# A change to a kernel

A Trainium2 kernel in Tile for eight cores. Each change is traced through the code before it is run; then its result is given, and at the end why.

## The inputs

From the reference program:

~~~python
kernel_name = 'mk_decoder_postln_d1_seqx_r4_565eb8'
~~~

The reference program's inputs, by name, type and shape, before any split over the cores:

~~~text
x: bfloat16 [8, 512, 256]
ctx_1024: bfloat16 [8, 512, 256]
L0_attn_Wq: bfloat16 [256, 256]
L0_attn_bq: bfloat16 [256]
L0_attn_Wk: bfloat16 [256, 64]
L0_attn_bk: bfloat16 [64]
L0_attn_Wv: bfloat16 [256, 64]
L0_attn_bv: bfloat16 [64]
L0_attn_Wo: bfloat16 [256, 256]
L0_attn_bo: bfloat16 [256]
L0_xattn_W_Q: bfloat16 [16, 256, 64]
L0_xattn_W_K: bfloat16 [16, 256, 64]
L0_xattn_W_V: bfloat16 [16, 256, 64]
L0_xattn_W_O: bfloat16 [16, 64, 256]
L0_xattn_b_Q: bfloat16 [16, 64]
L0_xattn_b_K: bfloat16 [16, 64]
L0_xattn_b_V: bfloat16 [16, 64]
L0_xattn_b_O: bfloat16 [256]
L0_ffn_gate_w: bfloat16 [256, 64]
L0_ffn_shared_gate_w: bfloat16 [256, 1]
L0_ffn_shared_gate_up_w: bfloat16 [256, 1024]
L0_ffn_shared_down_w: bfloat16 [512, 256]
L0_ffn_expert_gate_up_w: bfloat16 [64, 256, 256]
L0_ffn_expert_down_w: bfloat16 [64, 128, 256]
~~~

## The kernel

This version passes the check below. Parts that the changes do not touch are left out, as marked.

~~~python
import numpy as np
import concourse.bass as bass
from concourse import mybir
from concourse.libnrt import PhysicalAddress
from concourse.replica_groups import get_dma_mask_from_physical, logical_to_physical_core_id
BF = mybir.dt.bfloat16
F32 = mybir.dt.float32
I32 = mybir.dt.int32
FP = mybir.dt.float16
AF = mybir.ActivationFunctionType
ALU = mybir.AluOpType
AX = mybir.AxisListType.X
GROUPS = [list(range(8))]
MAGIC = 12582912.0
_ALL = ("core_a", "core_b", "hbm")
DUMP = None
def input_shard_spec():
    return {
        "x": (_ALL, None, None),
        "ctx_1024": (_ALL, None, None),
        "L0_ffn_expert_gate_up_w": (_ALL, None, None),
        "L0_ffn_expert_down_w": (_ALL, None, None),
    }
def to_first(logical, rank):
    me = logical_to_physical_core_id(logical, 0)
    there = logical_to_physical_core_id(logical - logical % 8 + rank, 0)
    return there, get_dma_mask_from_physical(me, there)
def _constants():
# ... lines 29 to 37 left out
    dmask = (p[:, None] % 8 == np.arange(8)[None, :]).astype(np.float32)
# ... lines 39 to 41 left out
    pcol = p[:, None].astype(np.float32)
    parts = dict(ident=ident, neg4k=neg4k, negge=negge, ones=ones, dmask=dmask, lomask=lomask,
                 iolo=np.broadcast_to(iolo, (128, 128)), iohi=np.broadcast_to(iohi, (128, 64)))
    parts32 = dict(reset=reset.reshape(128, 256), e128=np.broadcast_to(e128, (128, 256)), own=own, pcol=pcol,
                   ident=ident)
    return parts, parts32
def kernel(tc, ins, outs):
    nc = tc.nc
    import ml_dtypes
    from contextlib import ExitStack
    V, S, G, T, SY = nc.vector, nc.scalar, nc.gpsimd, nc.tensor, nc.sync
    out = outs[0]
    I = lambda n: ins[n]
    with ExitStack() as es:
        cp = es.enter_context(tc.tile_pool(name="const", bufs=1))
        wk = es.enter_context(tc.tile_pool(name="work", bufs=2))
        att = ExitStack()
        apool = att.enter_context(tc.tile_pool(name="attn", bufs=1))
        cur = {"p": apool}
        keep = {"wS", "sgl", "x2r", "x2b", "x2T", "gw", "sgu", "sdn", "egu", "edn", "zeros", "nhalf", "k16", "k32", "io", "eps", "dmf"}
        pp = att.enter_context(tc.tile_pool(name="probs", bufs=6))
        ps = es.enter_context(tc.tile_pool(name="ps_s", bufs=2, space=bass.MemoryType.PSUM))
        pa = es.enter_context(tc.tile_pool(name="ps_a", bufs=2, space=bass.MemoryType.PSUM))
        pm = es.enter_context(tc.tile_pool(name="ps_m", bufs=2, space=bass.MemoryType.PSUM))
        dr = es.enter_context(tc.tile_pool(name="dram", bufs=1, space=bass.MemoryType.DRAM))
        def ct(name, shape, dt=BF):
            return (cp if name in keep else cur["p"]).tile(shape, dt, name=name)
        def load(name, shape, src, dt=BF, eng=None):
            t = ct(name, shape, dt)
            (eng or SY).dma_start(out=t[:], in_=src)
            return t
        def dump(name, ap):
            if DUMP is not None:
                DUMP(nc, name, ap)
# ... lines 76 to 86 left out
        S.dma_start(out=k16[:, 0:128], in_=d16[:, 0:128])
# ... lines 88 to 90 left out
        V.memset(warm[:], 0.0)
        S.activation(out=warm[:], in_=warm[:], func=AF.Exp)
        wq = load("wq", [128, 2, 256], I("L0_attn_Wq")[:, :].rearrange("(a p) n -> p a n", p=128))
        wkk = load("wkk", [128, 2, 64], I("L0_attn_Wk")[:, :].rearrange("(a p) n -> p a n", p=128), eng=S)
        wv = load("wv", [128, 2, 64], I("L0_attn_Wv")[:, :].rearrange("(a p) n -> p a n", p=128), eng=S)
        K16, o = {}, 0
        for k, v in c16.items():
            K16[k] = k16[:, o:o + v.shape[1]]
            o += v.shape[1]
        K32, o = {}, 0
        for k, v in c32.items():
            K32[k] = k32[:, o:o + v.shape[1]]
            o += v.shape[1]
        ident = K16["ident"]
        br = ct("br", [32, 128])
        G.memset(br[:], 0.0)
        G.dma_start(out=br[0:4, :].rearrange("g (h c) -> g h c", c=32)[:, :, 0:16],
                    in_=I("L0_attn_bq")[:].rearrange("(h g d) -> g h d", h=4, g=4))
        G.dma_start(out=br[4:5, :].rearrange("g (h c) -> g h c", c=32)[:, :, 0:16],
                    in_=I("L0_attn_bk")[:].rearrange("(g h d) -> g h d", g=1, h=4))
# ... lines 111 to 119 left out
        KT = ct("KT", [128, 16, 512])
        S.dma_start(out=br2[0:8, :], in_=I("L0_xattn_b_Q")[:, :].rearrange("(a b) e -> a (b e)", b=2))
        S.dma_start(out=br2[8:16, :], in_=I("L0_xattn_b_K")[:, :].rearrange("(a b) e -> a (b e)", b=2))
        c_sb = load("c_sb", [128, 4, 256], I("ctx_1024")[:, :, :].rearrange("o (i p) h -> p (o i) h", p=128))
        bo = load("bo", [128, 256], I("L0_attn_bo")[:].partition_broadcast(128), eng=G)
        WK = ct("WK", [128, 2, 16, 64])
# ... lines 126 to 128 left out
        WV = ct("WV", [128, 2, 16, 64])
# ... lines 130 to 132 left out
        WQ = ct("WQ", [128, 2, 16, 64])
# ... lines 134 to 137 left out
        WO = load("WO", [128, 8, 256], I("L0_xattn_W_O")[:, :, :].rearrange("(a b) e d -> (b e) a d", b=2))
        bO = load("bO", [128, 256], I("L0_xattn_b_O")[:].partition_broadcast(128), eng=G)
        gw = ct("gw", [128, 2, 65])
        SY.dma_start(out=gw[:, :, 0:64], in_=I("L0_ffn_gate_w")[:, :].rearrange("(a p) n -> p a n", p=128))
        with nc.allow_non_contiguous_dma(reason="256 elements"):
            SY.dma_start(out=gw[:, :, 64:65], in_=I("L0_ffn_shared_gate_w")[:, :].rearrange("(a p) n -> p a n", p=128))
        sgu = load("sgu", [128, 2, 1024], I("L0_ffn_shared_gate_up_w")[:, :].rearrange("(a p) n -> p a n", p=128))
        sdn = load("sdn", [128, 4, 256], I("L0_ffn_shared_down_w")[:, :].rearrange("(a p) n -> p a n", p=128))
        SY.dma_start(out=k32[:], in_=d32[:, :])
# ... lines 147 to 149 left out
        ydram = dr.tile([4096, 256], BF, name="ydram")
        xtab = dr.tile([4096, 256], BF, name="xtab")
# ... lines 152 to 159 left out
        def ln_stats(src, name):
            st = wk.tile([128, 6], F32, name=name + "_st")
            V.bn_stats(out=st[:], in_=src)
            mv = wk.tile([128, 2], F32, name=name + "_mv")
            V.bn_aggr(out=mv[:], in_=st[:])
            ve = wk.tile([128, 1], F32, name=name + "_ve")
            V.tensor_scalar(out=ve[:], in0=mv[:, 1:2], scalar1=1e-5, scalar2=None, op0=ALU.add)
            rs = wk.tile([128, 1], F32, name=name + "_rs")
            G.tensor_tensor(out=rs[:], in0=ve[:], in1=nhalf[:, 0:1], op=ALU.pow)
            return mv, rs
        def ln_apply(dst, src, mv, rs):
            V.tensor_scalar(out=dst, in0=src, scalar1=mv[:, 0:1], scalar2=rs[:], op0=ALU.subtract, op1=ALU.mult)
        def layernorm(src, dsts, name):
            mv, rs = ln_stats(src, name)
            for d in dsts:
                ln_apply(d, src, mv, rs)
# ... lines 176 to 185 left out
        VA = ct("VA", [128, 4, 16, 65])
        V.memset(VA[:, :, :, 64:65], 1.0)
        QT = ct("QT", [128, 8, 512])
        Z2 = ct("Z2", [128, 4, 16, 64])
        x2r = ct("x2r", [128, 4, 256], F32)
        x2b = ct("x2b", [128, 4, 256])
        x2T = ct("x2T", [128, 2, 512])
        rl = ct("rl", [128, 2, 4, 16, 1], F32)
        def transpose_in(src, dst, a, pool, act=False):
            t = pool.tile([128, 512], BF, name="m")
            for i in range(4):
                T.transpose(t[:, i * 128:(i + 1) * 128], src[:, i, a * 128:(a + 1) * 128], ident)
            if act:
                S.activation(out=dst[:, a, :], in_=t[:], func=AF.Copy)
            else:
                V.tensor_copy(out=dst[:, a, :], in_=t[:])
        def bias2():
            t = pm.tile([128, 32], BF, name="m")
            T.transpose(t[:], br2[:], ident[0:32, 0:32])
            V.tensor_copy(out=bcol2[:], in_=t[:])
        def q1proj(g, hf, pool, act=False):
            t = pool.tile([128, 256], F32, name="m")
            for a in range(2):
                T.matmul(t[:], wqp[:, a, g, :, :], xT[:, a, hf * 256:(hf + 1) * 256], start=a == 0, stop=a == 1)
            o = qT[:, g, hf * 256:(hf + 1) * 256]
            if act:
                S.activation(out=o, in_=t[:], func=AF.Identity, bias=bcols[:, g:g + 1])
            else:
                V.tensor_scalar(out=o, in0=t[:], scalar1=bcols[:, g:g + 1], scalar2=None, op0=ALU.add)
        def v1proj():
            t = pm.tile([128, 4, 64], F32, name="m")
            for kb in range(4):
                for a in range(2):
                    T.matmul(t[:, kb, :], xT[:, a, kb * 128:(kb + 1) * 128], wv[:, a, :], start=a == 0, stop=a == 1)
            V.tensor_tensor(out=va[:, :, :, 0:16], in0=t[:].rearrange("p k (h d) -> p k h d", h=4),
                            in1=bv[:].rearrange("p (o h d) -> p o h d", o=1, h=4).to_broadcast([128, 4, 4, 16]), op=ALU.add)
        open_ = {}
        def kproj(hp, a, pool):
            if a == 0:
                open_["k", hp] = pool.tile([128, 512], F32, name="m")
            t = open_["k", hp]
            T.matmul(t[:], WK[:, a, 2 * hp:2 * hp + 2, :], cT[:, a, :], start=a == 0, stop=a == 1)
            if a == 1:
                kt = wk.tile([128, 512], BF, name="kt")
                V.tensor_scalar(out=kt[:], in0=t[:], scalar1=bcol2[:, 8 + hp:9 + hp], scalar2=None, op0=ALU.add)
                for h2 in range(2):
                    r = slice(64 * h2, 64 * h2 + 64)
                    G.tensor_copy(out=KT[r, 2 * hp + h2, :], in_=kt[r, :])
        def vproj(kb, hf, a, pool):
            if a == 0:
                open_["v", kb, hf] = pool.tile([128, 512], F32, name="m")
            t = open_["v", kb, hf]
            T.matmul(t[:], cT[:, a, kb * 128:(kb + 1) * 128], WV[:, a, 8 * hf:8 * hf + 8, :], start=a == 0, stop=a == 1)
            if a == 1:
                V.tensor_tensor(out=VA[:, kb, 8 * hf:8 * hf + 8, 0:64], in0=t[:].rearrange("p (h e) -> p h e", e=64),
                                in1=bV[:, hf * 512:(hf + 1) * 512].rearrange("p (h e) -> p h e", e=64), op=ALU.add)
        def qproj(q0, n, part, half, pool):
            m = 512 // n
            if half == 0:
                open_["q", q0, part] = pool.tile([128, m, n], F32, name="m")
            t = open_["q", q0, part]
            for j in range(half * m // 2, (half + 1) * m // 2):
                hp = part * m + j
                for a in range(2):
                    T.matmul(t[:, j, :], WQ[:, a, 2 * hp:2 * hp + 2, :], x1T[:, a, q0:q0 + n], start=a == 0, stop=a == 1)
            if half == 1:
                V.tensor_tensor(out=QT[:, part * m:part * m + m, q0:q0 + n], in0=t[:],
                                in1=bcol2[:, part * m:part * m + m].rearrange("p (j o) -> p j o", o=1).to_broadcast([128, m, n]), op=ALU.add)
        acc1 = {}
        class Step1:
            lag = 0
            def __init__(self, tiles, g, h0):
                self.tiles, self.g, self.h0 = tiles, g, h0
                self.nq, self.nh = 128 * len(tiles), 2 // len(tiles)
            def scores(self):
                q0 = self.tiles[0] * 128
                st = ps.tile([128, self.nh, 4, self.nq], F32, name="s")
                for h in range(self.nh):
                    for kb in range(4):
                        T.matmul(st[:, h, kb, :], kTp[:, self.h0 + h, kb * 128:(kb + 1) * 128], qT[:, self.g, q0:q0 + self.nq], start=True, stop=True)
                self.p = pp.tile([128, self.nh, 4, self.nq], BF, name="p")
                S.activation(out=self.p[:], in_=st[:], func=AF.Exp, scale=0.25, bias=shift[:])
            def values(self):
                if self.g == 0 and self.h0 == 0:
                    for i in self.tiles:
                        acc1[i] = pa.tile([128, 272], F32, name="acc")
                for h in range(self.nh):
                    c = (self.g * 4 + self.h0 + h) * 17
                    for n_, i in enumerate(self.tiles):
                        for kb in range(4):
                            T.matmul(acc1[i][:, c:c + 17], self.p[:, h, kb, n_ * 128:(n_ + 1) * 128], va[:, kb, self.h0 + h, :],
                                     start=kb == 0, stop=kb == 3)
        class Step2:
            lag = 1
            def __init__(self, tiles, hp):
                self.tiles, self.hp = tiles, hp
                self.base = tiles[0] * 128
                self.pieces, o = [], 0
                for kb in range(tiles[-1] + 1):
                    q0 = max(0, kb * 128 - self.base)
                    self.pieces.append((kb, q0, 128 * len(tiles) - q0, o))
                    o += 128 * len(tiles) - q0
                self.o = o
            def scores(self):
                st = ps.tile([128, 2, 512], F32, name="s")
                self.p = p = pp.tile([128, 2, 512], BF, name="p")
                for h2 in range(2):
                    for kb, q0, n, c in self.pieces:
                        T.matmul(st[:, h2, c:c + n], KT[:, 2 * self.hp + h2, kb * 128:(kb + 1) * 128],
                                 QT[:, self.hp, self.base + q0:self.base + q0 + n], start=True, stop=True)
                S.activation(out=p[:, :, 0:self.o], in_=st[:, :, 0:self.o], func=AF.Exp, scale=0.125, bias=shift[:])
                for kb, q0, n, c in self.pieces:
                    d = kb * 128 - self.base
# ... lines 299 to 302 left out
            def values(self):
                nt = len(self.tiles)
                per = 2 // nt
                if self.hp % per == 0:
                    acc1["c"] = pa.tile([128, nt, 2 * per, 65], F32, name="acc")
                acc = acc1["c"]
                for h2 in range(2):
                    hl = (self.hp % per) * 2 + h2
                    for n_, i in enumerate(self.tiles):
                        for kb, q0, n, c in self.pieces[:i + 1]:
                            b = c + n_ * 128 - q0
                            T.matmul(acc[:, n_, hl, :], self.p[:, h2, b:b + 128], VA[:, kb, 2 * self.hp + h2, :], start=kb == 0, stop=kb == i)
                if self.hp % per == per - 1:
                    h0 = 2 * (self.hp - per + 1)
                    t0 = self.tiles[0]
                    r = rl[:, 1, t0:t0 + nt, h0:h0 + 2 * per, :]
                    V.reciprocal(out=r, in_=acc[:, :, :, 64:65])
                    V.tensor_tensor(out=Z2[:, t0:t0 + nt, h0:h0 + 2 * per, :], in0=acc[:, :, :, 0:64],
                                    in1=r.to_broadcast([128, nt, 2 * per, 64]), op=ALU.mult)
        tmp = {}
        def sl(i):
            return slice(i * 128, (i + 1) * 128) if isinstance(i, int) else bass.ds(i * 128, 128)
        def kk(i):
            return i if isinstance(i, int) else "loop"
        def row(t, i):
            return t[:, i, :] if isinstance(i, int) else t[:, bass.ds(i, 1), :].rearrange("p o h -> p (o h)")
        def post1a(i):
            a3 = acc1[i][:].rearrange("p (h c) -> p h c", c=17)
            V.reciprocal(out=rl[:, 0, i], in_=a3[:, :, 16:17])
            z = wk.tile([128, 16, 16], BF, name="z1")
            V.tensor_tensor(out=z[:], in0=a3[:, :, 0:16], in1=rl[:, 0, i].to_broadcast([128, 16, 16]), op=ALU.mult)
            post1t(z, i)
        def post1t(z, i):
            zf = z[:].rearrange("p h d -> p (h d)")
            t = pm.tile([128, 2, 128], BF, name="m")
            for a in range(2):
                T.transpose(t[:, a, :], zf[:, a * 128:(a + 1) * 128], ident)
            tmp["zT", kk(i)] = wk.tile([128, 2, 128], BF, name="zT1")
            V.tensor_copy(out=tmp["zT", kk(i)][:], in_=t[:])
        def post1b(i):
            o_ = pm.tile([128, 256], F32, name="m")
            for a in range(2):
                T.matmul(o_[:], tmp["zT", kk(i)][:, a, :], wo[:, a, :], start=a == 0, stop=a == 1)
            pre = wk.tile([128, 256], F32, name="pre")
            V.tensor_tensor(out=pre[:], in0=o_[:], in1=row(xb, i), op=ALU.add)
            tmp["x", kk(i)] = wk.tile([128, 256], BF, name="x1b")
            layernorm(pre[:], [tmp["x", kk(i)][:], row(x1r, i)], "ln1")
            G.tensor_tensor(out=row(x1r, i), in0=row(x1r, i), in1=bO[:], op=ALU.add)
        def post1c(i):
            t = pm.tile([128, 2, 128], BF, name="m")
            for a in range(2):
                T.transpose(t[:, a, :], tmp["x", kk(i)][:, a * 128:(a + 1) * 128], ident)
            V.tensor_copy(out=x1T[:, :, sl(i)], in_=t[:])
        def post2a(i):
            post2t(Z2[:, i, :, :].rearrange("p h e -> p (h e)"), i)
        def post2t(zf, i):
            t = pm.tile([128, 8, 128], BF, name="m")
            for a in range(8):
                T.transpose(t[:, a, :], zf[:, a * 128:(a + 1) * 128], ident)
            tmp["zT", kk(i)] = wk.tile([128, 8, 128], BF, name="zT2")
            V.tensor_copy(out=tmp["zT", kk(i)][:], in_=t[:])
        def post2b(i):
            o_ = pm.tile([128, 256], F32, name="m")
            for a in range(8):
                T.matmul(o_[:], tmp["zT", kk(i)][:, a, :], WO[:, a, :], start=a == 0, stop=a == 7)
            pre = wk.tile([128, 256], F32, name="pre")
            V.tensor_tensor(out=pre[:], in0=o_[:], in1=row(x1r, i), op=ALU.add)
            tmp["pre", kk(i)] = pre[:], *ln_stats(pre[:], "ln1")
        def post2n(i):
            ln_apply(row(x2b, i), *tmp["pre", kk(i)])
        def post2r(i):
            ln_apply(row(x2r, i), *tmp["pre", kk(i)])
        z3T = ct("z3T", [128, 8, 128])
        def post2c(i, act=False):
            t = pm.tile([128, 2, 128], BF, name="m")
            for a in range(2):
                T.transpose(t[:, a, :], row(x2b, i)[:, a * 128:(a + 1) * 128], ident)
            if act:
                S.activation(out=x2T[:, :, sl(i)], in_=t[:], func=AF.Copy)
            else:
                V.tensor_copy(out=x2T[:, :, sl(i)], in_=t[:])
        wS = ct("wS", [128, 8, 4, 8])
        sgl = ct("sgl", [128, 4, 1], F32)
        def gate_l(i):
            lg = tmp["lg", kk(i)] = pm.tile([128, 65], F32, name="m")
            for a in range(2):
                T.matmul(lg[:], x2T[:, a, sl(i)], gw[:, a, :], start=a == 0, stop=a == 1)
        def gate_x(i):
            lg = tmp["lg", kk(i)]
            m8 = wk.tile([128, 8], F32, name="m8")
            V.max(out=m8[:], in_=lg[:, 0:64])
            nm = wk.tile([128, 1], F32, name="nm")
            V.tensor_scalar(out=nm[:], in0=m8[:, 0:1], scalar1=-1.0, scalar2=None, op0=ALU.mult)
            ex = wk.tile([128, 64], F32, name="ex")
            S.activation(out=ex[:], in_=lg[:, 0:64], func=AF.Exp, bias=nm[:])
            mk = wk.tile([128, 64], F32, name="mk")
            V.tensor_scalar(out=mk[:], in0=lg[:, 0:64], scalar1=m8[:, 7:8], scalar2=1.0, op0=ALU.is_ge, op1=ALU.subtract)
            S.activation(out=row(sgl, i), in_=lg[:, 64:65], func=AF.Copy)
            tmp["g", kk(i)] = ex, mk
        def gate_n(i):
            ex, mk = tmp["g", kk(i)]
            sm = wk.tile([128, 1], F32, name="sm")
            V.scalar_tensor_tensor(out=ex[:], in0=mk[:], scalar=1.0, in1=ex[:], op0=ALU.add, op1=ALU.mult, accum_out=sm[:])
            V.reciprocal(out=sm[:], in_=sm[:])
            w = wS[:, :, i, :] if isinstance(i, int) else wS[:, :, bass.ds(i, 1), :].rearrange("p s o e -> p (s o) e")
            V.scalar_tensor_tensor(out=w, in0=ex[:].rearrange("p (s e) -> p s e", s=8), scalar=sm[:],
                                   in1=mk[:].rearrange("p (s e) -> p s e", s=8), op0=ALU.mult, op1=ALU.add)
        def gate_a(i):
            gate_l(i)
            gate_x(i)
            gate_n(i)
        flag = ct("flag", [1, 1], I32)
        ok = ct("ok", [128, 128])
        def in_range(c0, c1):
            r = rl[:].rearrange("p a i h o -> p (a i h o)")[:, c0:c1]
            V.tensor_scalar(out=ok[:, c0:c1], in0=r, scalar1=1e-30, scalar2=None, op0=ALU.is_ge)
            V.scalar_tensor_tensor(out=ok[:, c0:c1], in0=r, scalar=1e25, in1=ok[:, c0:c1], op0=ALU.is_le, op1=ALU.mult)
        def count():
            cnt = wk.tile([128, 1], BF, name="cnt")
            with nc.allow_low_precision("whole numbers up to 128"):
                V.tensor_reduce(out=cnt[:], in_=ok[:], axis=AX, op=ALU.add)
            return cnt
        def check(cnt):
            t = pm.tile([1, 1], F32, name="m")
            T.matmul(t[:], cnt[:], K16["ones"][:, 0:1], start=True, stop=True)
            V.tensor_scalar(out=flag[:], in0=t[:], scalar1=16383.5, scalar2=None, op0=ALU.is_lt)
        def head_max(src, scale):
            mx = apool.tile([128, 1], F32, name="mx")
            V.tensor_reduce(out=mx[:], in_=src, axis=AX, op=ALU.max)
            V.tensor_scalar(out=mx[:], in0=mx[:], scalar1=-scale, scalar2=None, op0=ALU.mult)
            p = apool.tile([128, 512], BF, name="pf")
            S.activation(out=p[:], in_=src, func=AF.Exp, scale=scale, bias=mx[:])
            t = pm.tile([128, 4, 128], BF, name="m")
            for kb in range(4):
                T.transpose(t[:, kb, :], p[:, kb * 128:(kb + 1) * 128], ident)
            pT = apool.tile([128, 4, 128], BF, name="pT")
            V.tensor_copy(out=pT[:], in_=t[:])
            return pT
        def with_row_max(o3):
            zz = apool.tile([128, 16, 16], BF, name="zz")
            with tc.For_i(0, 4) as i:
                with tc.For_i(0, 16) as hd:
                    acc = pm.tile([128, 17], F32, name="m")
                    st = pa.tile([128, 512], F32, name="acc")
                    T.matmul(st[:], qT[:].rearrange("p g q -> p (g q)")[:, bass.ds((hd & 12) * 128 + i * 128, 128)], row(kTp, hd & 3), start=True, stop=True)
                    pT = head_max(st[:], 0.25)
                    for kb in range(4):
                        T.matmul(acc[:], pT[:, kb, :], row(va[:, kb], hd & 3), start=kb == 0, stop=kb == 3)
                    r = apool.tile([128, 1], F32, name="rf")
                    V.reciprocal(out=r[:], in_=acc[:, 16:17])
                    V.tensor_scalar(out=row(zz, hd), in0=acc[:, 0:16], scalar1=r[:], scalar2=None, op0=ALU.mult)
                post1t(zz, i)
                post1b(i)
                post1c(i)
            with tc.For_i(0, 8) as hp:
                t = pm.tile([128, 512], F32, name="m")
# ... lines 459 to 461 left out
            ki = apool.tile([128, 512], I32, name="ki")
            G.iota(ki[:], pattern=[[1, 512]], base=0, channel_multiplier=0)
            kf = apool.tile([128, 512], F32, name="kf")
            V.tensor_copy(out=kf[:], in_=ki[:])
            qi = apool.tile([128, 4], I32, name="qi")
            G.iota(qi[:], pattern=[[128, 4]], base=0, channel_multiplier=1)
            qf = apool.tile([128, 4], F32, name="qf")
            V.tensor_copy(out=qf[:], in_=qi[:])
            z2 = apool.tile([128, 16, 64], BF, name="z2")
            with tc.For_i(0, 4) as i:
                hide = apool.tile([128, 512], F32, name="hide")
                V.tensor_scalar(out=hide[:], in0=kf[:], scalar1=qf[:, bass.ds(i, 1)], scalar2=-3e38, op0=ALU.is_gt, op1=ALU.mult)
                with tc.For_i(0, 16) as hd:
                    acc = pm.tile([128, 65], F32, name="m")
                    st = pa.tile([128, 512], F32, name="acc")
                    T.matmul(st[:], QT[:].rearrange("p a q -> p (a q)")[:, bass.ds((hd & 14) * 256 + i * 128, 128)], row(KT, hd), start=True, stop=True)
                    sm_ = apool.tile([128, 512], F32, name="scf")
                    V.tensor_tensor(out=sm_[:], in0=st[:], in1=hide[:], op=ALU.add)
                    pT = head_max(sm_[:], 0.125)
                    for kb in range(4):
                        T.matmul(acc[:], pT[:, kb, :], row(VA[:, kb], hd), start=kb == 0, stop=kb == 3)
                    r = apool.tile([128, 1], F32, name="rf2")
                    V.reciprocal(out=r[:], in_=acc[:, 64:65])
                    V.tensor_scalar(out=row(z2, hd), in0=acc[:, 0:64], scalar1=r[:], scalar2=None, op0=ALU.mult)
                post2t(z2[:].rearrange("p h e -> p (h e)"), i)
                for a in range(8):
                    T.matmul(o3, tmp["zT", kk(i)][:, a, :], WO[:, a, :], start=a == 0, stop=a == 7)
                pre = wk.tile([128, 256], F32, name="pre")
                V.tensor_tensor(out=pre[:], in0=o3, in1=row(x1r, i), op=ALU.add)
                layernorm(pre[:], [row(x2b, i), row(x2r, i)], "ln1")
                post2c(i)
                gate_a(i)
        fill = {}
        def at(n, f, *a):
            fill.setdefault(n, []).append((f, a))
        at(0, q1proj, 1, 0, pm)
        at(1, q1proj, 2, 0, pm)
        at(2, q1proj, 3, 0, pm)
        at(2, transpose_in, c_sb, cT, 0, pm)
        at(3, transpose_in, c_sb, cT, 1, pm)
        at(3, bias2)
        for g in range(4):
            at(5 + 2 * g, q1proj, g, 1, pm)
        def halves(n, f, *a):
            at(n, f, *a, 0, pm)
            at(n + 1, f, *a, 1, pm)
        for i in range(6):
            halves(4 + 2 * i, kproj, i)
        halves(16, vproj, 0, 0)
        halves(18, vproj, 1, 0)
        for i in range(6, 8):
            halves(20 + 2 * i - 12, kproj, i)
        for i in range(4):
            halves(24 + 2 * i, qproj, 0, 256, i)
        halves(32, qproj, 256, 128, 0)
        halves(34, vproj, 0, 1)
        at(36, vproj, 1, 1, 0, pm)
        at(36, vproj, 1, 1, 1, pm)
        halves(37, qproj, 256, 128, 1)
        halves(39, vproj, 2, 0)
# ... lines 522 to 526 left out
        for i, (a_, b_, c_) in enumerate(((16, 18, 21), (17, 19, 22), (24, 26, 29), (32, 34, 37))):
            at(a_, post1a, i)
            at(b_, post1b, i)
            at(c_, post1c, i)
        for i, (a_, b_, c_) in enumerate(((43, 44, 47), (45, 46, 49), (50, 51, 55))):
            at(a_, post2a, i)
            at(b_, post2b, i)
            at(b_ if i < 2 else 54, post2n, i)
            if i < 2:
                at(b_, post2r, i)
            at(c_, post2c, i)
            if i == 2:
                at(52, in_range, 0, 112)
            if i < 2:
                at(c_ + 2, gate_a, i)
        steps = [Step1([0, 1], g, h) for g in range(4) for h in range(4)]
        steps += [Step1([i], g, h) for i in (2, 3) for g in range(4) for h in (0, 2)]
        steps += [Step2(tl, hp) for tl in ([0, 1], [2], [3]) for hp in range(8)]
        region = ExitStack()
        region.enter_context(tc.manual_schedule(engines={mybir.EngineType.PE}))
        if True:
            for a in range(2):
                V.tensor_copy(out=wqp[:, a, :, :, 0:16], in_=wq[:, a, :].rearrange("p (h g d) -> p g h d", h=4, g=4))
            V.tensor_copy(out=wkp[:, :, :, 0:16], in_=wkk[:].rearrange("p a (h d) -> p a h d", h=4))
            t = pa.tile([128, 32], BF, name="acc")
            transpose_in(x_sb, xT, 0, pm)
            transpose_in(x_sb, xT, 1, pm, True)
            T.transpose(t[:], br[:], ident[0:32, 0:32])
            V.tensor_copy(out=bcols[:], in_=t[:])
            tk = pa.tile([128, 512], F32, name="acc")
            for a in range(2):
                T.matmul(tk[:], wkp[:, a, :, :], xT[:, a, :], start=a == 0, stop=a == 1)
            def kpad(h):
                r = slice(32 * h, 32 * h + 32)
                V.tensor_scalar(out=kTp[r, h, :], in0=tk[r, :], scalar1=bcols[r, 4:5], scalar2=None, op0=ALU.add)
            kpad(0)
            q1proj(0, 0, pm, True)
            for h in range(1, 4):
                kpad(h)
            steps[0].scores()
            v1proj()
            steps[1].scores()
            for i in range(4):
                G.tensor_tensor(out=xb[:, i, :], in0=x_sb[:, i, :], in1=bo[:], op=ALU.add)
            io = ct("io", [128, 1024], mybir.dt.int16)
            G.iota(io[:], pattern=[[1, 1024]], base=128, channel_multiplier=0, allow_small_or_imprecise_dtypes=True)
            dmf = ct("dmf", [128, 8], FP)
            G.tensor_copy(out=dmf[:], in_=K16["dmask"])
            late = []
            tail = ExitStack()
            for n, s_ in enumerate(steps):
                if n + 2 < len(steps):
                    steps[n + 2].scores()
                if s_.lag:
                    late.append(s_)
                    if len(late) > 2:
                        late.pop(0).values()
                else:
                    s_.values()
                for f, a in fill.get(n, ()):
                    f(*a)
            tail.enter_context(tc.manual_schedule(engines={mybir.EngineType.DVE, mybir.EngineType.Activation, mybir.EngineType.Pool}))
            late[0].values()
            late[1].values()
            z3 = Z2[:, 3, :, :].rearrange("p h e -> p (h e)")
            def heads(a0, a1, pool, name):
                t = pool.tile([128, 8, 128], BF, name=name)
                for a in range(a0, a1):
                    T.transpose(t[:, a, :], z3[:, a * 128:(a + 1) * 128], ident)
                return t
            t = heads(0, 6, pm, "m")
            S.activation(out=z3T[:, 0:6, :], in_=t[:, 0:6, :], func=AF.Copy)
            in_range(112, 128)
            t = heads(6, 8, pa, "acc")
            o3 = ps.tile([128, 256], F32, name="s")[:]
            for a in range(6):
                T.matmul(o3, z3T[:, a, :], WO[:, a, :], start=a == 0, stop=False)
            V.tensor_copy(out=z3T[:, 6:8, :], in_=t[:, 6:8, :])
            cnt = count()
            check(cnt)
            for a in range(6, 8):
                T.matmul(o3, z3T[:, a, :], WO[:, a, :], start=False, stop=a == 7)
            post2r(2)
            bad = nc.values_load(flag[:], min_val=0, max_val=1, skip_runtime_bounds_check_because="the comparison writes 0 or 1")
            with tc.If(bad != 0, preferred_fallthrough_block=False):
                with_row_max(o3)
            pre = wk.tile([128, 256], F32, name="pre")
# ... lines 614 to 616 left out
            gate_x(2)
            ln_apply(x2b[:, 3, :], pre[:], mv, rs)
            post2c(3, True)
            gate_n(2)
            gate_l(3)
            ln_apply(x2r[:, 3, :], pre[:], mv, rs)
            gate_x(3)
            gate_n(3)
        dump("x2", x2r[:])
        att.close()
        cur["p"] = es.enter_context(tc.tile_pool(name="moe", bufs=1, reuse_waits="tile"))
        wb = ct("wb", [128, 32, 8])
        with tc.collective(replica_groups=GROUPS, shared_outs=[wb[:], xtab[:]], sems=2) as cc:
            n1 = cc.remote_dma_broadcast_einops(wb[:].rearrange("p (r i) e -> p r (i e)", r=8), wS[:].rearrange("p s i e -> p s (i e)"),
                                                 remote_sem=cc.sems[0], rearrange="R p S f -> S p R f")
            n2 = cc.remote_dma_broadcast_einops(xtab[:].rearrange("(r p i) h -> r p (i h)", r=8, p=128),
                                                x2b[:].rearrange("p i h -> p (i h)"), remote_sem=cc.sems[1], repeat="R p f -> S R p f")
            cc.wait_inc(cc.sems[0], n1, acquire=[wb[:]])
            cc.wait_inc(cc.sems[1], n2, acquire=[xtab[:]])
        act_s = ct("act_s", [128, 4, 512])
        def shared_up(f):
            st = ps.tile([128, 2, 512], F32, name="s")
            for u in range(2):
                for a in range(2):
                    T.matmul(st[:, u, :], sgu[:, a, u * 512 + f * 128:u * 512 + (f + 1) * 128], x2T[:, a, :], start=a == 0, stop=a == 1)
            sg = wk.tile([128, 512], F32, name="sg")
            S.activation(out=sg[:], in_=st[:, 0, :], func=AF.Tanh, scale=0.5)
            return f, st, sg
        def shared_gate(f, st, sg):
            shared_gate1(f, st, sg)
            shared_gate2(f, st, sg)
        def shared_gate1(f, st, sg):
            V.scalar_tensor_tensor(out=sg[:], in0=sg[:], scalar=1.0, in1=st[:, 0, :], op0=ALU.add, op1=ALU.mult)
        def shared_gate2(f, st, sg):
            V.tensor_tensor(out=act_s[:, f, :], in0=st[:, 1, :], in1=sg[:], op=ALU.mult)
        base = ct("base", [128, 4, 256], F32)
        sgs = ct("sgs", [128, 4, 1], F32)
        def shared_out():
            S.activation(out=sgs[:], in_=sgl[:], func=AF.Tanh, scale=0.5)
            V.tensor_scalar(out=sgs[:], in0=sgs[:], scalar1=1.0, scalar2=0.25, op0=ALU.add, op1=ALU.mult)
            for i in range(4):
                t = pm.tile([128, 256], F32, name="m")
                for f in range(4):
                    T.matmul(t[:], act_s[:, f, i * 128:(i + 1) * 128], sdn[:, f, :], start=f == 0, stop=f == 3)
                V.scalar_tensor_tensor(out=base[:, i, :], in0=t[:], scalar=sgs[:, i, :], in1=x2r[:, i, :], op0=ALU.mult, op1=ALU.add)
        late = [shared_up(0), shared_up(1)]
        shared_gate1(*late[0])
        mask = ct("mask", [128, 8, 32])
        V.tensor_scalar(out=mask[:], in0=wb[:].rearrange("p q e -> p e q"), scalar1=0.0, scalar2=None, op0=ALU.is_ge)
        shared_gate2(*late.pop(0))
        mflat = mask[:].rearrange("p e q -> p (e q)")
        cu = pm.tile([128, 2, 256], F32, name="m")
        T.matmul(cu[:, 0, :], K16["ones"], mflat, start=True, stop=True)
        T.matmul(cu[:, 1, :], K16["negge"], mflat, start=True, stop=False)
        T.matmul(cu[:, 1, :], K16["neg4k"], mflat, start=False, stop=True)
        late.append(shared_up(2))
        sc = ct("sc", [128, 256], F32)
        V.tensor_tensor_scan(out=sc[:], data0=K32["reset"], data1=cu[:, 0, :], initial=0.0, op0=ALU.mult, op1=ALU.add)
        pos = ct("pos", [128, 8, 32], F32)
        pf = pos[:].rearrange("p e q -> p (e q)")
        V.scalar_tensor_tensor(out=pf, in0=cu[:, 1, :], scalar=4088.5, in1=sc[:], op0=ALU.add, op1=ALU.add)
        key = ct("key", [128, 8, 32], F32)
        kf = key[:].rearrange("p e q -> p (e q)")
        G.tensor_tensor(out=kf, in0=K32["e128"], in1=pf, op=ALU.subtract)
        hb = ct("hb", [128, 32, 8], FP)
        V.tensor_scalar(out=hb[:], in0=pos[:].rearrange("p e q -> p q e"), scalar1=16 * MAGIC, scalar2=16 * MAGIC, op0=ALU.add, op1=ALU.subtract)
        lob = ct("lob", [128, 32, 8], FP)
        V.scalar_tensor_tensor(out=lob[:], in0=pos[:].rearrange("p e q -> p q e"), scalar=7.5, in1=hb[:], op0=ALU.add, op1=ALU.subtract)
        L = ct("L", [128, 32], F32)
        ohl = ct("ohl", [128, 32, 16, 8], FP)
        oh = ct("oh", [128, 32, 8, 8], FP)
        rhs = ct("rhs", [128, 3, 32, 64], FP)
        ix = pm.tile([128, 3, 8, 8], F32, name="m")
        NQ = 8
        hv = ct("hv", [128, 32, 8], FP)
        def hot_hi(qs):
            V.tensor_tensor(out=oh[:, qs], in0=hb[:, qs].rearrange("p q (o e) -> p q o e", o=1).to_broadcast([128, NQ, 8, 8]),
                            in1=K16["iohi"].rearrange("p (o l e) -> p o l e", o=1, l=8).to_broadcast([128, NQ, 8, 8]), op=ALU.is_equal)
            S.activation(out=rhs[:, 0, qs].rearrange("p q f -> p (q f)"), in_=oh[:, qs].rearrange("p q l e -> p (q l e)"),
                         func=AF.Copy, scale=K32["pcol"])
        hot_hi(slice(0, NQ))
        V.scalar_tensor_tensor(out=kf, in0=pf, scalar=120.5, in1=kf, op0=ALU.is_lt, op1=ALU.mult)
        V.tensor_reduce(out=L[:], in_=key[:].rearrange("p e q -> p q e"), axis=AX, op=ALU.max)
        V.tensor_scalar(out=hv[:], in0=L[:].rearrange("p (q o) -> p q o", o=1).to_broadcast([128, 32, 8]),
                        scalar1=-1.0, scalar2=2176.0, op0=ALU.mult, op1=ALU.add)
        for q0 in range(0, 32, NQ):
# ... lines 703 to 707 left out
            V.tensor_tensor(out=rhs[:, 1, qs].rearrange("p q (l e) -> p q l e", l=8), in0=oh[:, qs],
                            in1=wb[:, qs].rearrange("p q (o e) -> p q o e", o=1).to_broadcast([128, NQ, 8, 8]), op=ALU.mult)
            V.tensor_tensor(out=ohl[:, qs], in0=lob[:, qs].rearrange("p q (o e) -> p q o e", o=1).to_broadcast([128, NQ, 16, 8]),
                            in1=K16["iolo"].rearrange("p (o l e) -> p o l e", o=1, l=16).to_broadcast([128, NQ, 16, 8]), op=ALU.is_equal)
            for q in range(q0, q0 + NQ):
                T.matmul(ix[:].rearrange("p v l e -> p v (l e)"), ohl[:, q], rhs[:, :, q, :], start=q == 0, stop=q == 31)
        below = ct("below", [128, 8, 32])
        V.tensor_scalar(out=below[:].rearrange("p e q -> p (e q)"), in0=sc[:], scalar1=K32["pcol"], scalar2=None, op0=ALU.is_le)
        rr = ct("rr", [128, 8, 1], F32)
        V.tensor_reduce(out=rr[:], in_=below[:], axis=AX, op=ALU.add)
        rt = ct("rt", [128, 8], F32)
        tf = rr[:].rearrange("p e o -> p (e o)")
        V.tensor_scalar(out=tf, in0=tf, scalar1=31.0, scalar2=None, op0=ALU.min)
        V.tensor_scalar(out=rt[:], in0=tf, scalar1=-1.5, scalar2=0.25, op0=ALU.add, op1=ALU.mult)
        V.tensor_scalar(out=rt[:], in0=rt[:], scalar1=MAGIC, scalar2=MAGIC, op0=ALU.add, op1=ALU.subtract)
        V.scalar_tensor_tensor(out=rt[:], in0=rt[:], scalar=508.0, in1=tf, op0=ALU.mult, op1=ALU.add)
        dm = ct("dm", [128, 24, 8], F32)
        red = ct("red", [128, 24, 1], F32)
        lh2 = ct("lh2", [128, 24, 16], FP)
        ixf = ix[:].rearrange("p v l e -> p (v l) e")
        def collect(v0, v1, pool, name):
            r, n = slice(8 * v0, 8 * v1), 8 * (v1 - v0)
            V.tensor_tensor(out=dm[:, r], in0=ixf[:, r], in1=K16["dmask"].rearrange("p (o e) -> p o e", o=1).to_broadcast([128, n, 8]), op=ALU.mult)
            V.tensor_reduce(out=red[:, r], in_=dm[:, r], axis=AX, op=ALU.add)
            V.tensor_tensor(out=lh2[:, r], in0=red[:, r].to_broadcast([128, n, 16]),
                            in1=K16["lomask"].rearrange("p (o l) -> p o l", o=1).to_broadcast([128, n, 16]), op=ALU.mult)
            t = pool.tile([128, 3, 8], F32, name=name)
            for v in range(v0, v1):
                T.matmul(t[:, v, :], lh2[:, v * 8:(v + 1) * 8, :], dmf[:], start=True, stop=True)
            return t
        mt = collect(0, 1, pa, "acc")
        rowi = ct("rowi", [128, 8], I32)
        V.scalar_tensor_tensor(out=rowi[:], in0=mt[:, 0, :], scalar=4.0, in1=rt[:], op0=ALU.mult, op1=ALU.add)
        rr2 = ct("rr2", [128, 8], F32)
        V.scalar_tensor_tensor(out=rr2[:], in0=mt[:, 0, :], scalar=4.0, in1=rt[:], op0=ALU.mult, op1=ALU.add)
        mt = collect(1, 3, pm, "m")
        shared_gate(*late.pop(0))
        late.append(shared_up(3))
        wh = ct("wh", [128, 8], F32)
        V.tensor_scalar(out=wh[:], in0=mt[:, 1, :], scalar1=0.5, scalar2=None, op0=ALU.mult)
        hc = ct("hc", [128, 8], F32)
        V.tensor_copy(out=hc[:], in_=mt[:, 2, :])
        ish = ct("ish", [128, 8], F32)
        V.tensor_tensor(out=ish[:], in0=hc[:], in1=K32["own"], op=ALU.is_equal)
        cmb = ct("cmb", [128, 8, 1024])
        xs = ct("xs", [128, 8, 256])
        xsT = ct("xsT", [128, 8, 2, 128])
        oe = ct("oe", [128, 8, 256])
        for e in range(7, -1, -1):
            G.indirect_dma_start(out=xs[:, e, :], out_offset=None, in_=xtab[:],
                                 in_offset=bass.IndirectOffsetOnAxis(ap=rowi[:, e:e + 1], axis=0))
        def combine(e1):
            for e in (e1, e1 - 1):
                V.tensor_scalar(out=cmb[:, e, 0:128 * (e + 1)], in0=io[:, 0:128 * (e + 1)], scalar1=hc[:, e:e + 1], scalar2=wh[:, e:e + 1],
                                op0=ALU.is_equal, op1=ALU.mult)
        combine(7)
        V.scalar_tensor_tensor(out=ish[:], in0=ish[:], scalar=-65536.0, in1=rr2[:], op0=ALU.mult, op1=ALU.add)
        scat = ct("scat", [128, 8], I32)
        V.tensor_scalar(out=scat[:], in0=ish[:], scalar1=65536.0, scalar2=None, op0=ALU.add)
        for g_ in late:
            shared_gate(*g_)
        yh = ct("yh", [128, 8, 256])
        scs = []
        gates = {}
        def spread(e1):
            t = pm.tile([128, 2, 2, 128], BF, name="m")
            for k in range(2):
                for a in range(2):
                    T.transpose(t[:, k, a, :], xs[:, e1 - k, a * 128:(a + 1) * 128], ident)
            S.activation(out=xsT[:, 7 - e1:9 - e1], in_=t[:], func=AF.Copy)
        def up(e1):
            gps = pa.tile([128, 2, 2, 128], F32, name="acc")
            for u in range(2):
                for k in range(2):
                    for a in range(2):
                        T.matmul(gps[:, u, k, :], egu[:, e1 - k, a, u * 128:(u + 1) * 128], xsT[:, 7 - e1 + k, a, :], start=a == 0, stop=a == 1)
            sg = wk.tile([128, 256], F32, name="sge")
            gf = gps[:, 0].rearrange("p e c -> p (e c)")
            S.activation(out=sg[:], in_=gf, func=AF.Tanh, scale=0.5)
            V.scalar_tensor_tensor(out=sg[:], in0=sg[:], scalar=1.0, in1=gf, op0=ALU.add, op1=ALU.mult)
            gates[e1] = wk.tile([128, 2, 128], BF, name="ac")
            V.tensor_tensor(out=gates[e1][:].rearrange("p e c -> p (e c)"), in0=gps[:, 1].rearrange("p e c -> p (e c)"), in1=sg[:], op=ALU.mult)
        def down(e1):
            t = pm.tile([128, 2, 256], F32, name="m")
            for k in range(2):
                T.matmul(t[:, k, :], gates[e1][:, k, :], edn[:, e1 - k, :], start=True, stop=True)
            S.activation(out=oe[:, 7 - e1:9 - e1, :], in_=t[:], func=AF.Copy)
        part_ = {}
        def merge(e1, src):
            if src == 7:
                part_[e1] = [ps.tile([128, 2, 512], F32, name="s")]
# ... lines 799 to 802 left out
                        T.matmul(t[:, k, 0:256], cmb[:, e, (e1 - k) * 128:(e1 - k + 1) * 128], oe[:, 7 - e, :], start=e == 7, stop=e == e1 - k)
            if src == e1:
                for k in range(2):
                    h = e1 - k
                    V.tensor_copy(out=yh[:, 7 - h, :], in_=t[:, k, 0:256])
                    sc_ = G.indirect_dma_start(out=ydram[:], out_offset=bass.IndirectOffsetOnAxis(ap=scat[:, h:h + 1], axis=0),
                                               in_=yh[:, 7 - h, :], in_offset=None, bounds_check=4095, oob_is_err=False)
                    for q in scs:
                        tc.declare_no_dep(sc_.ins, q.ins, reason="rows are disjoint")
                    scs.append(sc_)
        spread(7)
        up(7)
        combine(5)
        spread(5)
        up(5)
        combine(3)
        spread(3)
        down(7)
        up(3)
        combine(1)
        merge(7, 7)
        down(5)
        spread(1)
        merge(5, 7)
        merge(5, 5)
# ... lines 828 to 837 left out
        shared_out()
        tail.close()
        t = ps.tile([128, 512], F32, name="s")
        for r in range(18):
            T.matmul(t[:], ident, yh[:, 6:8, :].rearrange("p e h -> p (e h)"), start=True, stop=True)
        ya = ct("ya", [128, 8, 4, 256])
        fin = ct("fin", [128, 4, 256])
        fall = ct("fall", [128, 8, 4, 256])
        yin = ydram[:].rearrange("(s p i) h -> (s p) (i h)", s=8, p=128)
        last = ExitStack()
        last.enter_context(tc.manual_schedule(engines={mybir.EngineType.DVE, mybir.EngineType.Activation, mybir.EngineType.Pool}))
        with tc.collective(replica_groups=GROUPS, shared_outs=[ya[:], fall[:]], sems=8) as cc:
            ns = []
            for i in range(4):
                ns.append(cc.remote_dma_broadcast_einops(ya[:, :, i], yin[:, i * 256:(i + 1) * 256], remote_sem=cc.sems[i], rearrange="R (S p) f -> S p R f"))
                for q in scs:
                    tc.add_manual_dep(cc.last_trigger.ins, q.ins.name,
                                      mybir.DependencyInfo(mybir.DependencyClass.Sync, mybir.DependencyReason.DATA), reason="scattered rows")
            norm = []
            def send(i):
                b, mv, rs = norm[i]
                V.reciprocal(out=rs[:], in_=rs[:])
                ln_apply(fin[:, i], b, mv, rs)
            for i in range(4):
                cc.wait_inc(cc.sems[i], ns[i], acquire=[ya[:, :, i]])
                t = pa.tile([128, 256], F32, name="acc")
                for r in range(8):
# ... lines 865 to 869 left out
                st = wk.tile([128, 6], F32, name="l3s")
                V.bn_stats(out=st[:], in_=b)
                mv = wk.tile([128, 2], F32, name="l3m")
                V.bn_aggr(out=mv[:], in_=st[:])
                rs = wk.tile([128, 1], F32, name="l3r")
                S.activation(out=rs[:], in_=mv[:, 1:2], func=AF.Sqrt, bias=eps[:])
                norm.append((b, mv, rs))
            send(3)
            for arm in tc.SwitchCoreId([mybir.EngineType.Pool, mybir.EngineType.SP], n=128):
                rank = arm.logical % 8
                if rank:
                    phys, mask = to_first(arm.logical, 0)
                    pa_ = PhysicalAddress.from_phys(phys)
                    for i in range(4):
                        cc.remote_dma(fall[:, rank, i], fin[:, i], remote_sem=cc.sems[4 + i], pid=pa_.pnc, routing_id=pa_.rid, dma_engine_mask=mask)
                else:
                    due = sum(bin(to_first(arm.logical + r, 0)[1]).count("1") for r in range(1, 8))
                    for i in range(4):
                        SY.dma_start(out=out[0, i * 128:(i + 1) * 128, :], in_=fin[:, i])
                        cc.wait_inc(cc.sems[4 + i], due, acquire=[fall[:, 1:8, i]])
                        for r0, r1 in ((1, 4), (4, 8)):
                            SY.dma_start(out=out[r0:r1, i * 128:(i + 1) * 128, :].rearrange("r p h -> p r h"), in_=fall[:, r0:r1, i])
        last.close()
        region.close()
~~~

## The check

Each version is built for the chip and then run in the instruction-level simulator with its race detector on. The run must end, and the outputs must be finite and agree with the reference within bounds. A version can fail by a data race, a semaphore race, a deadlock, NaN or inf, wrong values, a read of memory that it has not written, or a refusal by the build. The simulator fills memory that was never written with NaN and refuses most reads of bytes that still belong to an earlier tile. Tile gives a tile its slot at its first write; tiles of one tag take their slots in the order in which the code first writes them, while other ready work may be reordered; a deadlock over slots is found when the kernel is built.

## Change 1, to the kernel above

~~~diff
--- before.py
+++ after.py
@@ -492,6 +492,9 @@
                 post2c(i)
                 gate_a(i)
         fill = {}
+        dmf = ct("dmf", [128, 8], FP)
+        def half_mask():
+            V.tensor_copy(out=dmf[:], in_=K16["dmask"])
         def at(n, f, *a):
             fill.setdefault(n, []).append((f, a))
         at(0, q1proj, 1, 0, pm)
@@ -500,6 +503,7 @@
         at(2, transpose_in, c_sb, cT, 0, pm)
         at(3, transpose_in, c_sb, cT, 1, pm)
         at(3, bias2)
+        at(40, half_mask)
         for g in range(4):
             at(5 + 2 * g, q1proj, g, 1, pm)
         def halves(n, f, *a):
@@ -570,8 +574,6 @@
                 G.tensor_tensor(out=xb[:, i, :], in0=x_sb[:, i, :], in1=bo[:], op=ALU.add)
             io = ct("io", [128, 1024], mybir.dt.int16)
             G.iota(io[:], pattern=[[1, 1024]], base=128, channel_multiplier=0, allow_small_or_imprecise_dtypes=True)
-            dmf = ct("dmf", [128, 8], FP)
-            G.tensor_copy(out=dmf[:], in_=K16["dmask"])
             late = []
             tail = ExitStack()
             for n, s_ in enumerate(steps):
@@ -626,29 +628,34 @@
         att.close()
         cur["p"] = es.enter_context(tc.tile_pool(name="moe", bufs=1, reuse_waits="tile"))
         wb = ct("wb", [128, 32, 8])
-        with tc.collective(replica_groups=GROUPS, shared_outs=[wb[:], xtab[:]], sems=2) as cc:
+        swap = ExitStack()
+        cc = swap.enter_context(tc.collective(replica_groups=GROUPS, shared_outs=[wb[:], xtab[:]], sems=2))
+        if True:
             n1 = cc.remote_dma_broadcast_einops(wb[:].rearrange("p (r i) e -> p r (i e)", r=8), wS[:].rearrange("p s i e -> p s (i e)"),
                                                  remote_sem=cc.sems[0], rearrange="R p S f -> S p R f")
             n2 = cc.remote_dma_broadcast_einops(xtab[:].rearrange("(r p i) h -> r p (i h)", r=8, p=128),
                                                 x2b[:].rearrange("p i h -> p (i h)"), remote_sem=cc.sems[1], repeat="R p f -> S R p f")
             cc.wait_inc(cc.sems[0], n1, acquire=[wb[:]])
-            cc.wait_inc(cc.sems[1], n2, acquire=[xtab[:]])
         act_s = ct("act_s", [128, 4, 512])
-        def shared_up(f):
-            st = ps.tile([128, 2, 512], F32, name="s")
+        def shared_up(f, pair=False):
+            if pair:
+                st = [pa.tile([128, 512], F32, name="acc")[:] for _ in range(2)]
+            else:
+                t = ps.tile([128, 2, 512], F32, name="s")
+                st = [t[:, 0, :], t[:, 1, :]]
             for u in range(2):
                 for a in range(2):
-                    T.matmul(st[:, u, :], sgu[:, a, u * 512 + f * 128:u * 512 + (f + 1) * 128], x2T[:, a, :], start=a == 0, stop=a == 1)
-            sg = wk.tile([128, 512], F32, name="sg")
-            S.activation(out=sg[:], in_=st[:, 0, :], func=AF.Tanh, scale=0.5)
+                    T.matmul(st[u], sgu[:, a, u * 512 + f * 128:u * 512 + (f + 1) * 128], x2T[:, a, :], start=a == 0, stop=a == 1)
+            sg = ct(f"sg{f}", [128, 512], F32)
+            S.activation(out=sg[:], in_=st[0], func=AF.Tanh, scale=0.5)
             return f, st, sg
         def shared_gate(f, st, sg):
             shared_gate1(f, st, sg)
             shared_gate2(f, st, sg)
         def shared_gate1(f, st, sg):
-            V.scalar_tensor_tensor(out=sg[:], in0=sg[:], scalar=1.0, in1=st[:, 0, :], op0=ALU.add, op1=ALU.mult)
+            V.scalar_tensor_tensor(out=sg[:], in0=sg[:], scalar=1.0, in1=st[0], op0=ALU.add, op1=ALU.mult)
         def shared_gate2(f, st, sg):
-            V.tensor_tensor(out=act_s[:, f, :], in0=st[:, 1, :], in1=sg[:], op=ALU.mult)
+            V.tensor_tensor(out=act_s[:, f, :], in0=st[1], in1=sg[:], op=ALU.mult)
         base = ct("base", [128, 4, 256], F32)
         sgs = ct("sgs", [128, 4, 1], F32)
         def shared_out():
@@ -669,7 +676,7 @@
         T.matmul(cu[:, 0, :], K16["ones"], mflat, start=True, stop=True)
         T.matmul(cu[:, 1, :], K16["negge"], mflat, start=True, stop=False)
         T.matmul(cu[:, 1, :], K16["neg4k"], mflat, start=False, stop=True)
-        late.append(shared_up(2))
+        late += [shared_up(2), shared_up(3, True)]
         sc = ct("sc", [128, 256], F32)
         V.tensor_tensor_scan(out=sc[:], data0=K32["reset"], data1=cu[:, 0, :], initial=0.0, op0=ALU.mult, op1=ALU.add)
         pos = ct("pos", [128, 8, 32], F32)
@@ -735,14 +742,13 @@
             for v in range(v0, v1):
                 T.matmul(t[:, v, :], lh2[:, v * 8:(v + 1) * 8, :], dmf[:], start=True, stop=True)
             return t
-        mt = collect(0, 1, pa, "acc")
+        mt = collect(0, 1, pm, "m")
         rowi = ct("rowi", [128, 8], I32)
         V.scalar_tensor_tensor(out=rowi[:], in0=mt[:, 0, :], scalar=4.0, in1=rt[:], op0=ALU.mult, op1=ALU.add)
         rr2 = ct("rr2", [128, 8], F32)
         V.scalar_tensor_tensor(out=rr2[:], in0=mt[:, 0, :], scalar=4.0, in1=rt[:], op0=ALU.mult, op1=ALU.add)
         mt = collect(1, 3, pm, "m")
-        shared_gate(*late.pop(0))
-        late.append(shared_up(3))
+        shared_gate(*late.pop())
         wh = ct("wh", [128, 8], F32)
         V.tensor_scalar(out=wh[:], in0=mt[:, 1, :], scalar1=0.5, scalar2=None, op0=ALU.mult)
         hc = ct("hc", [128, 8], F32)
@@ -753,6 +759,8 @@
         xs = ct("xs", [128, 8, 256])
         xsT = ct("xsT", [128, 8, 2, 128])
         oe = ct("oe", [128, 8, 256])
+        cc.wait_inc(cc.sems[1], n2, acquire=[xtab[:]])
+        swap.close()
         for e in range(7, -1, -1):
             G.indirect_dma_start(out=xs[:, e, :], out_offset=None, in_=xtab[:],
                                  in_offset=bass.IndirectOffsetOnAxis(ap=rowi[:, e:e + 1], axis=0))
@@ -764,8 +772,7 @@
         V.scalar_tensor_tensor(out=ish[:], in0=ish[:], scalar=-65536.0, in1=rr2[:], op0=ALU.mult, op1=ALU.add)
         scat = ct("scat", [128, 8], I32)
         V.tensor_scalar(out=scat[:], in0=ish[:], scalar1=65536.0, scalar2=None, op0=ALU.add)
-        for g_ in late:
-            shared_gate(*g_)
+        shared_gate(*late.pop(0))
         yh = ct("yh", [128, 8, 256])
         scs = []
         gates = {}
@@ -812,6 +819,7 @@
                     scs.append(sc_)
         spread(7)
         up(7)
+        shared_gate(*late.pop(0))
         combine(5)
         spread(5)
         up(5)
~~~

### Trace

1. The hunks, in the diff's order.
   - `dmf = ct("dmf", ...)` moves up beside `fill`; `half_mask` does the copy on VectorE. The tile is [128, 8] fp16 in the `const` pool.
   - `at(40, half_mask)` queues it for trip 40 of the step loop.
   - The old GpSimd copy into `dmf` goes.
   - The first collective is opened through `swap = ExitStack()`; the wait on `cc.sems[1]` (xtab) leaves this place.
   - `shared_up` gains `pair`: two one-bank tiles of `pa` tag `acc`, otherwise one two-bank `ps` tile. `sg` moves from `wk` (bufs=2) to `sg0`..`sg3` in `moe`.
   - `late += [shared_up(2), shared_up(3, True)]`.
   - `collect(0, 1, ...)` goes from `pa`/`acc` to `pm`/`m`; `shared_gate(*late.pop())` follows `collect(1, 3)`, and `shared_up(3)` goes from there.
   - `cc.wait_inc(cc.sems[1], ...)` and `swap.close()` go just before the gathers.
   - The loop over `late` becomes one `pop(0)` before `yh` and one after `up(7)`.

2. Does `half_mask` run, and before `dmf` is read? Steps number 16 for tiles [0, 1], 2·4·2 = 16 for the single tiles of the first attention, and 3·8 = 24 for the second: 56, so n runs 0..55. Trip 40 exists, and `for f, a in fill.get(n, ())` calls it with no arguments. `at` is defined before `at(40, half_mask)`. The first read is `T.matmul(t[:, v, :], lh2[...], dmf[:], ...)` in `collect`, after the loop. `"dmf"` is in `keep`, so `att.close()` does not free it.

3. Is its source written, and the operand legal? `K16["dmask"]` is a slice of `k16`. The printed DMA covers columns 0:128; the rest of the load is among left-out lines. The same slice was read by the removed GpSimd copy at a point before trip 0, and `collect` reads it too, so the read only moves later. A VectorE copy SBUF to SBUF with bf16 in and fp16 out is a cast, which the Trainium skill's VectorE page lists among what that engine does. The mask holds 0 and 1, exact in fp16.

4. Names and types in `shared_up`. Unpaired, `st = [t[:, 0, :], t[:, 1, :]]`; paired, two `[:]` access patterns of [128, 512] F32. All uses are `st[u]`, `st[0]`, `st[1]`, consistently. Each matmul writes 512 fp32 = 2048 bytes, one bank; each of the two groups has its own bank and runs a=0 with start, a=1 with stop. `ps` 2·2 + `pa` 2 + `pm` 2 = 8 banks, unchanged.

5. The `late` list by hand. Start [0, 1]; `shared_gate1(*late[0])`, then `shared_gate2(*late.pop(0))` leaves [1]. `late +=` gives [1, 2, 3]. `late.pop()` takes 3, leaving [1, 2]. Before `yh`, `pop(0)` takes 1. After `up(7)`, `pop(0)` takes 2. The rows of `act_s` come out as 0, 3, 1, 2: all four before `shared_out()` reads them. The order does not matter, since each f has its own `act_s[:, f, :]` and its own `sg{f}`.

6. Can the `ps` slots block? Up 0 and up 1 take both slots. `shared_up(2)` needs the slot of 0, released by `shared_gate2` of 0, which is ahead of it in the VectorE text and waits only on up 0 and on `mask` ahead of it. `mask` waits on `wb`, not on later PE work. Next, `merge(7, 7)` takes a `ps` tile. By then gate 1 (before `yh`) and gate 2 (after `up(7)`) both stand earlier in the text. `merge(5, 7)` takes the other slot. No cycle is visible here.

7. Can the `pa` slots block? PE is in written order (`region`), so up 3's pair must get both `acc` slots before the `ix` matmuls. Their former holders: the accumulators of `late[0].values()` and `late[1].values()`, and `heads(6, 8, pa, "acc")`, read last by `V.tensor_copy(out=z3T[:, 6:8, :], ...)`. All those readers are earlier. The old `collect(0, 1, pa, ...)` would have needed a slot while up 3 holds both, with gate 3 after it in VectorE order: that would have been a cycle. It now takes `pm`. Next `acc` user: `up(7)`, after gate 3, the reader of both tiles. `up(5)` takes the second slot, also free.

8. Can `pm` block with the extra tile? `cu` and `ix` hold the two slots. `collect(0, 1)` needs one at its first matmul. `cu` is read by the scan into `sc` and by `pf`, both early on VectorE. `ix` stays live. Then `collect(1, 3)`: the first tile is read by `rowi` and `rr2`, both written before it, so that slot frees. Should the slot of `ix` be wanted instead, the last read of `ix` is the `dm` multiply of `collect(1, 3)`, which precedes the matmul that writes the new tile. Either way it closes. `spread(7)` comes after `wh` and `hc` have read `mt`; `down(7)` follows the xsT copy.

9. ScalarE order. The Tanh of up 3 now precedes the `rhs` scaling of `hot_hi`. It waits on PE matmuls that need only `x2T`, `sgu` and the two free `acc` slots, so the `rhs` work behind it is delayed, not blocked. Its write of `sg3` is the tile's only one before gate 3 reads and rewrites it.

10. Space. Four `sg` tiles cost 8192 bytes a partition; `wk` loses 2·2048. Large `moe` tiles: `cmb`, `ya`, `fall` 16 KiB each, `rhs` 12 KiB, `ohl` 8 KiB, about ten at 4 KiB or less; roughly 115 KiB with `sg`. `const` is near 35 KiB and `wk` near 16. That is far from about 208 KiB. `moe` reuses the bytes of `attn`, whose tiles are finished by the dependencies that Tile tracks.

11. The collective held open: is anything read early? `wb` is read by `mask`, after `cc.wait_inc(cc.sems[0], n1, acquire=[wb[:]])`. `xtab` is read only by the gathers, and `cc.wait_inc(cc.sems[1], n2, acquire=[xtab[:]])` stands right before them. Each broadcast has its own semaphore and its own count, so neither wait can be met by the other's increments. This fits the Trainium skill's DMA page: one semaphore per transfer in flight, and wait for the full amount.

12. Is the longer body a danger for the sources or for the next collective? `wS` and `x2b` are not written again after the sends. `swap.close()` comes before `tail.close()` and before the second `tc.collective`, so the two never overlap. Work between triggers and waits occurs in the second collective too: its loop takes `pa` and `wk` tiles between `cc.wait_inc` calls, so a body with compute and new tiles is a form the builder accepts.

13. Could moving the wait form a cycle across cores? Both broadcasts are issued before any wait. Reaching the `sems[1]` wait needs `wb` from every core and local work only; no core must finish its gathers before another's `x2b` is sent. Work ahead of the wait on GpSimd, such as the `key` subtraction, depends on `pos`, hence on `wb` alone.

14. Weighing. No step gives a fault certain on any schedule. The riskiest new access is up 3's pair holding both `acc` slots across `collect`; it closes on `mt = collect(0, 1, pm, "m")` and on `shared_gate(*late.pop())` before `up(7)`. The early read of `wb` closes on its own wait. What remains is the collective's exit behaviour, not printed. The forecast is a pass.

Verdict before the run: it passes the check (chance of passing: 84 in 100).

### Result

The version passed the check.

## Why change 1 passed

A near version deadlocked:

~~~text
concourse.bass_interp.DeadlockException: Deadlock detected!
Tile sg_2062 (needed by I-2063, InstActivation from kernel.py::650) is waiting for a slot of tag 'sg' (without tag= or offset=, a tile's tag is its name) of pool 'work' (bufs=2); all of that tag's slots are held by sg_2039, sg_2054.
If the tiles on a line above must be live at the same time, raise bufs= for their tag or give some of them another tag.
Core 0, ins I-2081, InstActivation from kernel.py::702 deadlocked waiting for instruction I-2063, InstActivation from kernel.py::650 to start in instruction I-2081
[cut]
~~~

From that version to this one:

~~~diff
--- before.py
+++ after.py
@@ -647,5 +647,5 @@
                 for a in range(2):
                     T.matmul(st[u], sgu[:, a, u * 512 + f * 128:u * 512 + (f + 1) * 128], x2T[:, a, :], start=a == 0, stop=a == 1)
-            sg = wk.tile([128, 512], F32, name="sg")
+            sg = ct(f"sg{f}", [128, 512], F32)
             S.activation(out=sg[:], in_=st[0], func=AF.Tanh, scale=0.5)
             return f, st, sg
~~~

The change holds where three gates are pending at once. After `late += [shared_up(2), shared_up(3, True)]` the list holds 1, 2 and 3, so three `sg` tiles are live. `sg = ct(f"sg{f}", [128, 512], F32)` gives each its own name in `moe`, so the Tanh of `shared_up(3, True)` waits for no earlier gate to free an `sg` slot.

The near version kept `wk.tile(..., name="sg")`, with bufs=2. Its message says that `sg_2062`, needed by I-2063, waits for tag 'sg' while `sg_2039` and `sg_2054` hold both slots; these are likely the tiles of f=1 and f=2. `tail` keeps ScalarE, VectorE and Pool in written order. So I-2081, likely the `rhs` scaling of `hot_hi`, stands behind I-2063. The `ix` matmuls need `rhs`, `collect` needs `ix`, and the gates of 3, 1 and 2 come after `collect` in VectorE order. The gate of f=1, which would free a slot, is thus never reached.

The rule comes from the code and the message: a tag with two slots cannot serve three live tiles when the release stands behind the waiting write. The earlier kernel kept two live, because `shared_gate(*late.pop(0))` stood before `late.append(shared_up(3))`.

On a chip. No chip run of this version is shown, and a pass in the simulator leaves that open.

The trace in hindsight. The forecast was right. Step 5 decided it: it ran `late` by hand and named "its own `sg{f}`", but did not show that two `sg` slots would have closed a cycle; steps 6 to 8 tested only PSUM tags. Its "The order does not matter" holds for the values of `act_s` only: by step 7, gate 3 must stand before `up(7)`. Step 9's "need only" leaves out PE order: the matmuls of up 3 stand behind those of `cu`, which need `mask`.

Step 7: "the accumulators of `late[0].values()` and `late[1].values()`" is false: for tile [3] `per` is 2, so hp 6 allocates and hp 7 reuses one accumulator. It also omits `st` of `with_row_max`, which is read earlier too.

Step 13: "Reaching the `sems[1]` wait" is false: `wait_inc` by default executes nothing, and the gathers that read `xtab` wait.

Step 3's load of `dmask` and step 10's `const` total rested on left-out lines. Step 3 also names the wrong page: the Trainium skill lists the cast in its architecture overview and its advanced-details page, not on the VectorE page. The pass settles the collective's exit, doubted in step 14.

To carry over. When a change leaves more results pending before their consumers run, count the live tiles of every tag they use, SBUF scratch as well as PSUM, against bufs, and check whether the release stands behind the waiting write in an engine kept in written order.
